# A change to a kernel

A Trainium2 kernel in raw Bass. Each change is traced through the code before it is run; then its result is given, and at the end why.

## The kernel

This version passes the check below. Parts that the changes do not touch are left out, as marked.

~~~python
from contextlib import ExitStack
import concourse.bass as bass
from concourse import mybir
F32 = mybir.dt.float32
F32R = mybir.dt.float32r
U8 = mybir.dt.uint8
BF16 = mybir.dt.bfloat16
ALU = mybir.AluOpType
ACT = mybir.ActivationFunctionType
AX = mybir.AxisListType
LN_EXP = "natural_log_exp_and_others"
P = 128
D = 512
DC = D // P
B = 8
L = 128
TOK = B * L
HALF = TOK // 2
HB = B // 2
H = 4
# ... lines 21 to 26 left out
CH = 1024
N_IN = 11
N_CONV = 6
IN_CHUNKS = (N_IN + 1) // 2
OUT_CHUNK = IN_CHUNKS
GU_CHUNK = OUT_CHUNK + 2
LOOP_CHUNK = GU_CHUNK + 2
RAW = 4
N_GROUP = NM
G0 = 2
HALF_K = DC // 2 * P
B12, B22, B11, B21, T1, T2, T3, T4 = range(8)
N_SET = 8
A11, A12, A22, S1, S2, S3, S4 = range(7)
PRODUCTS = ((A11, B11), (S2, T2), (S1, T1), (S3, T3), (S4, B22), (A22, T4), (A12, B21))
P1, P6, P5, P7, P3, P4, P2 = range(7)
WD_SET = tuple(moving for _, moving in PRODUCTS)
RING = (0, 1, 4, 5, 2, 3, 6, 7)
GATE_ORDER = (3, 1, 2, 0)
LAST_GATE, LAST_UP = N_GROUP - 2, N_GROUP - 1
POOL_WD = (0, 1, 2)
RAW_AT = 0
SETS_AT = RAW_AT + 2 * CH
STATION_AT = SETS_AT + N_SET * 2 * CH
SIDE_AT = STATION_AT + 7 * CH
ARENA = SIDE_AT + 4 * CH
SEQ = tuple((g, n) for g in range(G0, LAST_GATE) for n in range(7)) + (
    (LAST_GATE, P1), (LAST_GATE, P6), (LAST_GATE, P5), (LAST_GATE, P7), (LAST_UP, P1), (LAST_GATE, P3),
    (LAST_UP, P6), (LAST_GATE, P4), (LAST_UP, P5), (LAST_GATE, P2), (LAST_UP, P7), (LAST_UP, P3),
    (LAST_UP, P4), (LAST_UP, P2))
SEGS = ((0, 8), (8, 10), (10, 12), (12, 14))
END_SEGS = ((0, 8), (8, 9), (9, 10), (10, 11), (11, 14))
IN_ORDER = tuple((m, hf) for hf in range(2) for m in range(4)) \
    + tuple((m, hf) for m in range(4, N_IN) for hf in range(2))
# ... lines 61 to 66 stand in the diff
def raw_slot(n):
    return n % RAW if n < LOOP_CHUNK else (n - LOOP_CHUNK) % RAW
def group_load(g):
    return LOOP_CHUNK - G0 + g
def wd_load(i):
    return group_load(N_GROUP) + i
def base_load(i):
    return wd_load(NM // 2) + i
def landed(n):
    return 16 * sum(raw_slot(i) == raw_slot(n) for i in range(n + 1))
def made(g, n):
    return SEQ.index((g, n)) + 1
def group_made(g):
    return max(made(g, n) for n in range(7))
def build(nc, x, ctx, ctxT, wstream, conv_w, conv_b, a_log, d_skip, dt_bias, ln1_w, ln2_w,
          gate_lora, expert_bias, lora_b, out):
    es = ExitStack()
    with es:
        def sb(name, shape, dt=F32):
            return es.enter_context(nc.sbuf_tensor(name, shape, dt))
        def sem(name):
            return es.enter_context(nc.semaphore(name))
        arena = -(-nc.sbuf_base // 32) * 32
        sb("arena", [P, 4 * ARENA], U8)
        def at(name, word, shape, dt=F32):
            return nc.alloc_sbuf_tensor_at(name, shape, dt, offset=arena + 4 * word)
        sets_t = at("sets", SETS_AT, [P, N_SET * 2 * CH], F32R)
        setsS = sets_t[:, :].rearrange("p (m s c n) -> p m s c n", m=N_SET, s=2, c=2)
        wdS = sets_t[:, :].rearrange("p (m s n) -> p m s n", m=N_SET, s=2)
        colsT = sets_t[:, B22 * 2 * CH:B22 * 2 * CH + 2 * 2 * DC * HALF] \
            .rearrange("p (b s c t) -> p b s c t", b=2, s=2, c=DC)
        sets = at("sets_f32", SETS_AT, [P, N_SET * 2 * CH])[:, :] \
            .rearrange("p (m s c n) -> p m s c n", m=N_SET, s=2, c=2)
        station_t = at("station", STATION_AT, [P, 2 * 2 * NM * P], F32R)
        groupS = station_t[:, :].rearrange("p (b s n) -> p b s n", b=2, s=2)
        hidS = groupS
        yS = station_t[:, 0:3 * CH].rearrange("p (b s n) -> p b s n", b=3, s=2)
        ringS = station_t[:, 3 * CH:7 * CH].rearrange("p (b s n) -> p b s n", b=2, s=2)
        side_t = at("side", SIDE_AT, [P, 4 * CH], F32R)
        sideS = side_t[:, :].rearrange("p (s n) -> p s n", s=2)
        side = at("side_f32", SIDE_AT, [P, 4 * CH])
        raw = at("raw", RAW_AT, [P, RAW, CH])
# ... lines 109 to 115 stand in the diff
        part1 = (tmp[:, 4 * D:5 * D], tmp[:, 5 * D:6 * D])
        u2u3 = (tmp[:, 6 * D:7 * D], side[:, 4 * D:5 * D])
        u4 = (side[:, 5 * D:6 * D], side[:, 6 * D:7 * D])
        c22 = (side[:, 2 * D:3 * D], side[:, 3 * D:4 * D])
        szT = big[:, 0:4096].rearrange("p (h t) -> p h t", h=H)
        lb = big[0:3 * E * RANK, 0:D]
        cT = big[:, 4096:8192].rearrange("p (h t) -> p h t", h=H)
        xT = big[:, 8192:9216]
        bT = big[:, 9216:10240]
        dI = big[:, 10240:10752].rearrange("p (h q) -> p h q", h=H)
        dec = big[:, 10752:11776].rearrange("p (b h q) -> p b h q", b=2, h=H)
        negcs = big[0:H, 11776:12800]
        spare = big[:, 12800:13312].bitcast(BF16)
        sq_out = spare[:, 0:D]
        future = spare[:, D:2 * D].rearrange("p (h q) -> p h q", h=H)
        ln2r = big[:, 13824:14336]
        hid = big[:, :].rearrange("p (t n) -> p t n", t=B)
        hn = tmp[:, 0:1024].rearrange("p (b n) -> p b n", b=2)
        acc = tmp[:, 1024:2048].rearrange("p (b n) -> p b n", b=2)
        ln1row = acc[0:1, 0, :]
        dt_row = tmp[0:H, 2048:3072]
        sel = tmp[0:H, 3072:3584].rearrange("p (h q) -> p h q", h=H)
        u1 = tmp[:, 0:512]
        u2 = tmp[:, 512:1536].rearrange("p (b n) -> p b n", b=2)
        u3 = tmp[:, 1536:2048]
        qT = tmp[:, 2048:2560]
        u_last = qT
        x2T = tmp[:, 2560:3072]
        ex = tmp[:, 3072:3200]
        exT = tmp[:, 3200:3328]
        zm = tmp[:, 3328:3456]
        stats = tmp[:, 3456:3474].rearrange("p (k s) -> p k s", k=3)
        lg = tmp[:, 3488:3488 + 3 * E].rearrange("p (k e) -> p k e", k=3)
        idle = dec[:, 0, 0:2, :].bitcast(BF16)
# ... lines 150 to 156 stand in the diff
        cw = sb("cw", [P, N_CONV, 4])
        cb = sb("cb", [P, N_CONV])
        dsk = small[:, 5:5 + H]
        dtb = small[0:H, 2:3]
        alog = small[0:H, 3:4]
        expa = small[0:H, 4:5]
        ga = sb("ga", [P, DC, E + E * RANK])
        zmT = sb("zmT", [3 * E * RANK, P], F32R)
        lbS = sb("lbS", [3 * E * RANK, D], F32R)
        eb = sb("eb", [P, E])
        codes = sb("codes", [P, E])
        ssq = sb("ssq", [P, 2, B])
        rst = sb("rst", [P, 2, B])
        mv = small[:, 17:23].rearrange("p (k s) -> p k s", k=3)
        lrs = small[:, 9:12]
        sm = small[:, 12:15]
        gm = small[:, 15:17]
        LN1_BANK = 7
        bank = [es.enter_context(nc.psum_tensor(f"bank{i}", [P, D], F32)) for i in range(8)]
        x_in = [sem(f"x_in{t}") for t in range(B)]
        const_in, taps_in = sem("const_in"), sem("taps_in")
        ln1_in, ln1_ps = sem("ln1_in"), sem("ln1_ps")
        raw_in = [sem(f"raw_in{i}") for i in range(RAW)]
        ctx_in = [sem(f"ctx_in{i}") for i in range(2)]
        stored = sem("stored")
        pool_setup = sem("pool_setup")
        zm_clear = sem("zm_clear")
        vec_setup = sem("vec_setup")
        idle_ok = sem("idle_ok")
        expa_ok = sem("expa_ok")
        w_hi = sem("w_hi")
        w0_hi, w0_lo, dt_lo = sem("w0_hi"), sem("w0_lo"), sem("dt_lo")
        w_lo = sem("w_lo")
        sq1, lr1, rs1, hn1 = sem("sq1"), sem("lr1"), sem("rs1"), sem("hn1")
        hT_ps, hT_hi, hT_lo = sem("hT_ps"), sem("hT_hi"), sem("hT_lo")
# ... lines 192 to 197 stand in the diff
        y_hi, y_lo = sem("y_hi"), sem("y_lo")
        op_done, h_ok, hx_ok = sem("op_done"), sem("h_ok"), sem("hx_ok")
        sq2, lr2, rs2, hn2 = sem("sq2"), sem("lr2"), sem("rs2"), sem("hn2")
        h2_ps, h2_hi, h2_lo = sem("h2_ps"), sem("h2_hi"), sem("h2_lo")
        gu_done, sg_ok, hid_ok = sem("gu_done"), sem("sg_ok"), sem("hid_ok")
        h2_f32, t_lo_last = sem("h2_f32"), sem("t_lo_last")
        t_step, t_f32, t_hi, t_lo = sem("t_step"), sem("t_f32"), sem("t_hi"), sem("t_lo")
        g_sum, g_hi, g_lo = sem("g_sum"), sem("g_hi"), sem("g_lo")
        st_done, st_p1, st_u2, st_u4, st_u3 = sem("st_done"), sem("st_p1"), sem("st_u2"), sem("st_u4"), sem("st_u3")
        st_c22, st_c12, st_c21, st_c11 = sem("st_c22"), sem("st_c12"), sem("st_c21"), sem("st_c11")
        consumed = (st_p1, st_u2, st_c22, st_u3, st_c12, st_c21, st_c11)
        gate_ok, up11_ok, up_ok = sem("gate_ok"), sem("up11_ok"), sem("up_ok")
        wd_hi, wd_lo, wd_lo2 = sem("wd_hi"), sem("wd_lo"), sem("wd_lo2")
        bw_hi, bw_lo = sem("bw_hi"), sem("bw_lo")
        hid0_hi, hid0_lo = sem("hid0_hi"), sem("hid0_lo")
        lb_ok = sem("lb_ok")
        hid_hi, hid_lo, down_ps = sem("hid_hi"), sem("hid_lo"), sem("down_ps")
        ln_u, ln_st, ln_mv, ln_log, ln_rs, ln_out = (
            [sem(f"ln{i}_{what}") for i in (1, 2, 3)] for what in ("u", "st", "mv", "log", "rs", "out"))
        q_ps, q_ok, sc_ps, mx_ok, ex_ok = sem("q_ps"), sem("q_ok"), sem("sc_ps"), sem("mx_ok"), sem("ex_ok")
        rinv_ok, exT_ps, exT_ok, pv_ps = sem("rinv_ok"), sem("exT_ps"), sem("exT_ok"), sem("pv_ps")
        x2_ps, x2_ok, x2_hi, x2_lo = sem("x2_ps"), sem("x2_ok"), sem("x2_hi"), sem("x2_lo")
        route_ps, lg_step, z_step, zm_ok = sem("route_ps"), sem("lg_step"), sem("z_step"), sem("zm_ok")
        zmT_ps, zmT_ok, ffn_ps = sem("zmT_ps"), sem("zmT_ok"), sem("ffn_ps")
# ... lines 222 to 227 stand in the diff
            return slice(B12, B22 + 1) if t % 2 else slice(B11, B21 + 1)
        def h2_cols(t, part):
            return setsS[:, h2_sets(t), part, :, bass.ts(t // 2, P)]
        def h2_rows(t):
            if t < B - 2:
                first = T3 if t % 2 else T1
                return sets[:, first:first + 2, 0, :, bass.ts(2 if t < 2 else 3, P)]
            return tmp[:, bass.ds((4 + t - (B - 2)) * D, D)].rearrange("p (g c q) -> p g c q", g=2, c=2)
        def h2_bank(t):
            return 4 if t < B - 2 else t
        def h2_turned(t):
            return bank[h2_bank(t)][:, :].rearrange("p (g c q) -> p g c q", g=2, c=2)
        def classic(ab, odd, part, c):
            first = B12 if odd else B11
            return setsS[:, first + c // 2, part, c % 2, bass.ts(ab, HALF // 2)]
        def t_rows(i):
            return sets[:, T1:T4 + 1, 1, :, bass.ts(i, P)]
        def t_cols(i, part):
            return setsS[:, T1:T4 + 1, part, :, bass.ts(i, P)]
        def hid_block(m, odd):
            return hid.rearrange("p (i two) n -> p two i n", two=2)[:, odd, :, bass.ts(m, P)]
        def hid_half(m, ab):
            return hid[:, HB * ab:HB * (ab + 1), bass.ts(m, P)].rearrange("p (i two) n -> p two i n", two=2)
        def by_parity(ap):
            return ap.rearrange("p (two i n) -> p two i n", two=2, i=2)
        def product_bank(g, n):
            return bank[RING[SEQ.index((g, n)) % 8]][:, :]
        def wd(part, k):
            return wdS[:, WD_SET[k // 2], part, bass.ts(k % 2, D)]
# ... lines 257 to 260 left out
        def context(t):
            return (big[:, bass.ds(t * (NM * P), D)], big[:, bass.ds(t * (NM * P) + D, D)])
        @block.sync
        def _(sp):
            def load_chunk(n):
                sp.dma_start(raw[:, raw_slot(n), :], wstream[n]).then_inc(raw_in[raw_slot(n)], 16)
            def load_rows(t0, t1):
                for t in range(t0, t1):
                    sp.dma_start(rows[:, t, :], x[t]).then_inc(x_in[t], 16)
# ... lines 270 to 288 left out
            for g in range(G0, N_GROUP):
# ... lines 290 to 298 left out
                first = LOOP_CHUNK + 3 * (g // 2 - 1) + 1
                sp.dma_start(raw[:, raw_slot(n), :].rearrange("p (a n) -> p a n", a=2),
                             wstream[first:first + 2, :, bass.ts(g % 2, D)].rearrange("a p n -> p a n")) \
# ... lines 302 to 315 left out
            for i in range(2):
                n = base_load(i)
                wait_wd_lo(sp, NM // 2 - RAW + i)
                sp.dma_start(raw[:, raw_slot(n), :], wstream[LOOP_CHUNK + 3 * (NM // 2 - 1) + 1 + i]) \
                    .then_inc(raw_in[raw_slot(n)], 16)
            for t in range(B):
                sp.wait_ge(hid_lo, t + 1)
                if t >= 2:
                    sp.wait_ge(ctx_in[t % 2], 32 * (t // 2))
                keyT, key = context(t)
                sp.dma_start(keyT, ctxT[t]).then_inc(ctx_in[t % 2], 16)
                sp.dma_start(key, ctx[t]).then_inc(ctx_in[t % 2], 16)
            sp.wait_ge(stored, 16 * B)
        @block.gpsimd
        def _(pool):
            pool.memset(ident[:, :], 0.0).then_inc(pool_setup, 1)
            pool.memset(sel, 1.0).then_inc(pool_setup, 1)
            pool.wait_ge(pool_setup, 2)
            pool.affine_select(out=ident[:, :], in_=ident[:, :], compare_op=ALU.not_equal, fill=1.0,
                               base=0, pattern=[[-1, P]], channel_multiplier=1).then_inc(pool_setup, 1)
            pool.affine_select(out=sel, in_=sel, compare_op=ALU.is_equal, fill=0.0,
                               base=0, pattern=[[-1, H], [0, P]], channel_multiplier=1).then_inc(pool_setup, 1)
            pool.memset(future, 0.0).then_inc(pool_setup, 1)
            pool.wait_ge(pool_setup, 5)
            pool.tensor_copy(identb[:, :], ident[:, :]).then_inc(pool_setup, 1)
            pool.affine_select(out=future, in_=future, compare_op=ALU.is_ge, fill=FUTURE, base=0,
                               pattern=[[0, H], [1, L]], channel_multiplier=-1).then_inc(pool_setup, 1)
# ... lines 343 to 348 stand in the diff
            for q in range(2):
                q_ = bass.ts(q, D)
                pool.wait_ge(w0_hi, q + 1)
                pool.tensor_tensor(ringS[:, 0, 1, q_], raw[:, raw_slot(0), q_], ringS[:, 0, 0, q_].bitcast(F32),
                                   ALU.subtract).then_inc(w0_lo, 1)
                if q == 0:
                    pool.wait_ge(w0_lo, 1)
                    pool.tensor_copy(blocks(ringS[:, 0, 0, 0:D])[:, :, DT_LO:DT_LO + H],
                                     blocks(ringS[:, 0, 1, 0:D])[:, :, 0:H].bitcast(F32)).then_inc(dt_lo, 1)
            pool.wait_ge(w0_lo, 2)
# ... lines 359 to 364 stand in the diff
                    pool.wait_ge(lb_ok, 1)
                    third = slice(2 * E * RANK, 3 * E * RANK)
                    pool.tensor_tensor(lbS[third, :], lb[third, :], lbS[third, :].bitcast(F32), ALU.subtract) \
                        .then_inc(lb_ok, 1)
                    pool.wait_ge(lb_ok, 2)
            def skip(b):
                d = dec[:, b % 2, :, :]
                if b == 0:
                    pool.wait_ge(vec_setup, 2)
                pool.wait_ge(att_ok, H * (b + 1))
                pool.tensor_tensor(d, d, dI, ALU.add).then_inc(attd_ok, 1)
            def residual(b):
                pool.wait_ge(h_ok, b + 1)
                pool.tensor_tensor(rows[:, b, :], rows[:, b, :], acc[:, b % 2, :], ALU.add).then_inc(hx_ok, 1)
            def t_low(i):
                pool.wait_ge(t_hi, i + 1)
                pool.tensor_tensor(t_cols(i, 1), t_rows(i), t_cols(i, 0).bitcast(F32), ALU.subtract).then_inc(t_lo, 1)
            skip(0)
            for i in range(2):
                lo_part(OUT_CHUNK + i, sideS[:, 1, bass.ts(i, CH)], sideS[:, 0, bass.ts(i, CH)])
            skip(1)
            lo_part(GU_CHUNK, ringS[:, 0, 1, :], ringS[:, 0, 0, :])
            for b in range(B + 1):
                if b + 2 < B:
                    skip(b + 2)
                if b >= 1:
                    residual(b - 1)
                if b == 7:
                    lo_part(GU_CHUNK + 1, ringS[:, 1, 1, :], ringS[:, 1, 0, :])
            def weight_sums(g):
# ... lines 395 to 404 left out
                pool.tensor_tensor(s3, a11, a21, ALU.subtract).then_inc(g_sum, 1)
                pool.wait_ge(g_sum, 4 * i + 1)
                pool.tensor_tensor(s2, s1, a11, ALU.subtract).then_inc(g_sum, 1)
                pool.wait_ge(g_sum, 4 * i + 3)
                pool.tensor_tensor(s4, a12, s2, ALU.subtract).then_inc(g_sum, 1)
            def up_product(g, k, ready, value):
# ... lines 411 to 414 left out
                pool.tensor_tensor(hid_block(m, hf), blocks(sg[:, k, :]), blocks(value), ALU.mult).then_inc(up_ok, 1)
            def wd_low(j):
                n = wd_load(j)
                pool.wait_ge(wd_hi, j + 1)
                pool.tensor_tensor(wdS[:, WD_SET[j], 1, :], raw[:, raw_slot(n), :],
                                   wdS[:, WD_SET[j], 0, :].bitcast(F32), ALU.subtract).then_inc(wd_lo2, 1)
# ... lines 421 to 438 left out
        IN_BANK = [2 + n % 6 if n <= N_DVE_IP else (7, 2, 3, 4)[(n - N_DVE_IP - 1) % 4] for n in range(2 * N_IN)]
# ... lines 440 to 444 left out
        def three_pass(pe, ps, a_hi, a_lo, b_hi, b_lo, first, last):
            pe.matmul(ps, a_hi, b_lo, start=first, stop=False)
# ... lines 447 to 449 left out
        def _(pe):
            def turn_h(t):
# ... lines 452 to 454 left out
                for c in range(DC):
                    mm = pe.transpose(bank[t % 2][:, bass.ts(c, P)], hn[:, t % 2, bass.ts(c, P)], ident[:, :])
                mm.then_inc(hT_ps, 1)
            def in_proj(n, parts=1, part=0):
# ... lines 459 to 466 left out
                pe.wait_ge(hT_lo, HB * hf + (part + 1) * HB // parts)
                for before in range(n - 1, -1, -1):
                    if IN_BANK[before] == IN_BANK[n]:
                        if IN_ORDER[before][0] == 0:
                            pe.wait_ge(sp_sum, IN_ORDER[before][1] + 1)
                        elif before < N_DVE_IP:
                            pe.wait_ge(cv_tap, 3 * CONV_ORDER.index(IN_ORDER[before]) + 3)
                        else:
                            pe.wait_ge(z_done, before - N_DVE_IP + 1)
                        break
                w = ringS[:, (m // 2) % 2, :, bass.ts(m % 2, D)]
                q = bass.ts(part, width)
                for c in range(DC):
                    if m == 0:
                        for s in (1, 0):
                            mm = pe.matmul(bank[IN_BANK[n]][:, bass.ts(part, width)], w[:, 0, bass.ts(c, P)],
                                           colsT[:, hf, s, c, q], start=(c == 0 and s == 1), stop=(c == DC - 1 and s == 0))
                        continue
                    mm = three_pass(pe, bank[IN_BANK[n]][:, bass.ts(part, width)], w[:, 0, bass.ts(c, P)],
                                    w[:, 1, bass.ts(c, P)], colsT[:, hf, 0, c, q], colsT[:, hf, 1, c, q],
                                    c == 0, c == DC - 1)
                if part == parts - 1:
                    mm.then_inc(ip_done, 1)
            def scores_of(b):
                pe.wait_ge(cs_ok, b + 1)
                if b >= 2:
                    pe.wait_ge(dec_exp, H * (b - 1))
# ... lines 494 to 502 stand in the diff
                    pe.wait_ge(sp_relu, 2)
                else:
                    pe.wait_ge(xb_ok, b)
                pe.transpose(bank[5][:, 0:P], xT[:, tok(b)], ident[:, :])
                pe.transpose(bank[5][:, P:P + H], negcs[:, tok(b)], ident[0:H, 0:H])
                pe.transpose(bank[5][:, P + H:P + 2 * H], dt_row[:, tok(b)], ident[0:H, 0:H])
                if b >= 1:
                    pe.wait_ge(att_ok, H * b)
                pe.matmul(bank[6][:, :], bT[:, tok(b)], cT[:, :, tok(b)], start=True, stop=True).then_inc(s1_done, 1)
            def y_of(b):
                pe.wait_ge(attd_ok, b + 1)
                pe.wait_ge(xb_ok, b + 1)
                if b >= 1:
                    pe.wait_ge(y_gated, b)
                else:
                    pe.wait_ge(z_done, 6)
                pe.matmul(bank[7][:, :], xb[:, b % 2, 0:P], dec[:, b % 2, :, :], start=True, stop=True) \
                    .then_inc(y_ps, 1)
            def out_proj(b):
                if b == 0:
                    pe.wait_ge(w_lo, OUT_CHUNK + 2)
                    pe.wait_ge(z_done, 2 * H)
                pe.wait_ge(y_lo, b + 1)
                if b >= 2:
                    pe.wait_ge(h_ok, b - 1)
                for c in range(DC):
                    mm = three_pass(pe, bank[2 + b % 2][:, :],
# ... lines 530 to 532 left out
            def turn_h2(b):
# ... lines 534 to 537 left out
                for c in range(DC):
                    mm = pe.transpose(bank[bk][:, bass.ts(c, P)], acc[:, b % 2, bass.ts(c, P)], ident[:, :])
                mm.then_inc(h2_ps, 1)
            def half_block(par, ab, g, odd):
                for c in range(DC):
                    col = g * D + c * P
                    mm = three_pass(pe, bank[4 * par + 2 * ab + g][:, bass.ts(odd, HALF // 2)],
                                    ringS[:, par, 0, col:col + P], ringS[:, par, 1, col:col + P],
# ... lines 546 to 553 left out
            def keep_warm(count, bk, weights, values):
                for _ in range(count):
# ... lines 556 to 559 left out
            pe.wait_ge(vec_setup, 1)
            pe.wait_ge(ln1_in, 16)
            pe.matmul(bank[LN1_BANK][:, :], ones[0:1, :], ln1row, start=True, stop=True).then_inc(ln1_ps, 1)
            pe.wait_ge(pool_setup, 3)
# ... lines 564 to 579 left out
            for n in range(4, 2 * N_IN):
# ... lines 581 to 606 left out
            def strassen(g, n):
# ... lines 608 to 617 left out
                for c in range(2):
                    w = bass.ds(a * HALF_K + c * P, P)
# ... lines 620 to 663 left out
            def turn_x1(t):
                pe.wait_ge(ln_out[0], t + 1)
                for c in range(DC):
                    mm = pe.transpose(bank[2][:, bass.ts(c, P)], u1[:, bass.ts(c, P)], ident[:, :])
                mm.then_inc(q_ps, 1)
            def turn_halves(t, src, ready, banks, done):
                pe.wait_ge(ready, t + 1)
                for c in range(DC):
                    mm = pe.transpose(bank[banks[c // 2]][:, bass.ts(c % 2, P)], src[:, bass.ts(c, P)], ident[:, :])
# ... lines 673 to 684 left out
            def turn_ex(t):
                pe.wait_ge(ex_ok, t + 1)
                pe.transpose(bank[4][:, P:2 * P], ex, ident[:, :]).then_inc(exT_ps, 1)
# ... lines 688 to 691 left out
            def turn_x2(t, par):
                pe.wait_ge(ln_out[1], t + 1)
                for c in range(DC):
                    mm = pe.transpose(bank[3][:, bass.ts(c, P)], u2[:, par, bass.ts(c, P)], ident[:, :])
# ... lines 696 to 714 left out
            def turn_z(t):
                pe.wait_ge(zm_ok, t + 1)
                pe.transpose(bank[7][:, P:2 * P], zm, ident[:, :]).then_inc(zmT_ps, 1)
# ... lines 718 to 784 left out
        def _(act):
# ... lines 786 to 788 left out
            def ring_hi(n):
                if n >= 2:
                    act.wait_ge(ip_done, last_of_chunk(n - 2) + 1)
                hi_part(n, ringS[:, n % 2, 0, :])
# ... lines 793 to 800 left out
            def norm1_squares(t0, t1):
                for t in range(t0, t1):
# ... lines 803 to 805 left out
                    squares(0, t, rows[:, t, :], sq1)
            def norm1(t0, t1):
                norm1_squares(t0, t1)
                if t0 == 0:
                    act.wait_ge(vec_setup, 1)
# ... lines 811 to 814 left out
            def softplus_rest(hf):
                n = IN_ORDER.index((0, hf))
                act.wait_ge(ip_done, n + 1)
                act.activation(dt_row[:, half(hf)], bank[IN_BANK[n]][DT_LO:DT_LO + H, :], ACT.Copy).then_inc(sp_rest, 1)
            def softplus_abs(hf):
                n = IN_ORDER.index((0, hf))
                act.wait_ge(sp_sum, hf + 1)
                act.activation(negcs[:, half(hf)], dt_row[:, half(hf)], ACT.Abs, bias=dtb[:, 0:1]).then_inc(sp_abs, 1)
            def softplus(hf):
                v = negcs[:, half(hf)]
# ... lines 825 to 828 left out
            def conv_last_tap(i):
                m, n = CONV_ORDER[i][0] - 1, conv_product(i)
                act.wait_ge(ip_done, n + 1)
# ... lines 832 to 836 left out
            def z_silu(i):
                n = N_DVE_IP + i
                act.wait_ge(ip_done, n + 1)
# ... lines 840 to 842 left out
            def decay(b):
# ... lines 844 to 848 left out
                for h in range(H):
                    act.activation(dec[:, b % 2, h, :], bank[b % 2][:, bass.ts(h, L)], ACT.Exp,
# ... lines 851 to 858 left out
            def hi_of_h2(b):
                act.wait_ge(h2_ps, b + 1)
                if b == 0:
                    act.wait_ge(ip_done, 2 * N_IN)
# ... lines 863 to 876 left out
            def first_hi(q):
                q_ = bass.ts(q, D)
                act.wait_ge(raw_in[raw_slot(0)], 16)
                act.activation(ringS[:, 0, 0, q_], raw[:, raw_slot(0), q_], ACT.Copy).then_inc(w0_hi, 1)
# ... lines 881 to 924 left out
            for i in range(2):
                hi_part(OUT_CHUNK + i, sideS[:, 0, bass.ts(i, CH)])
            decay(1)
            for i in range(4, 2 * H):
                z_silu(i)
                if i == 5:
                    act.wait_ge(ip_done, last_of_chunk(IN_CHUNKS - 2) + 1)
                    hi_part(GU_CHUNK, ringS[:, 0, 0, :])
            act.preload_act_table_set(LN_EXP)
            for b in range(B + 1):
# ... lines 935 to 946 left out
                if b == 6:
                    hi_part(GU_CHUNK + 1, ringS[:, 1, 0, :])
# ... lines 949 to 999 left out
            def bw_high(i):
                n = base_load(i)
                act.wait_ge(raw_in[raw_slot(n)], landed(n))
                act.activation(sideS[:, 0, bass.ts(i, CH)], raw[:, raw_slot(n), :], ACT.Copy).then_inc(bw_hi, 1)
# ... lines 1004 to 1040 left out
            def split_hid(t, par, first_use=False):
                if not first_use:
                    act.wait_ge(down_ps, t - 1)
                act.activation(hidS[:, par, 0, :], big[:, bass.ds(t * (NM * P), NM * P)], ACT.Copy) \
# ... lines 1045 to 1051 left out
            def store(t, u=u3):
                act.wait_ge(ln_out[2], t + 1)
                act.dma_start(out[bass.ds(t, 1)].rearrange("a p n -> (a p) n"), u).then_inc(stored, 16)
# ... lines 1055 to 1099 left out
                tail(2 * j + 1, 1)
                tail(2 * j + 2, 0)
            last = B - 1
            rstd(0, last - 1)
            rstd(2, last - 3)
            copy_q(last - 1)
            copy_x2(last - 2)
            store(last - 3)
            exp_scores(last - 1)
            rstd(1, last - 1)
            rstd(0, last)
            copy_x2(last - 1)
            copy_halves(last, qT, q_ps, (2, 0), q_ok)
            copy_z(last - 2)
            exp_scores(last)
            rstd(1, last)
            copy_halves(last, x2T, x2_ps, (3, 5), x2_ok)
            copy_z(last - 1)
            rstd(2, last - 2)
            store(last - 2)
            copy_z(last)
            rstd(2, last - 1)
            rstd(2, last, slot=0)
            store(last - 1, u1)
            store(last, u_last)
        @block.vector
        def _(v):
# ... lines 1127 to 1132 stand in the diff
                if t >= 2:
                    v.wait_ge(hT_ps, t - 1)
                v.scalar_tensor_tensor(out=hn[:, t % 2, :], in0=rows[:, t, :], scalar=rst[:, 0, t:t + 1],
                                       in1=bank[LN1_BANK][:, :], op0=ALU.mult, op1=ALU.mult).then_inc(hn1, 1)
            def low(t, src, hi_ready, done):
                v.wait_ge(hi_ready, t + 1)
                v.tensor_tensor(token_cols(t, 1), blocks(src), token_cols(t, 0).bitcast(F32),
                                ALU.subtract).then_inc(done, 1)
            def low1(t):
                low(t, bank[t % 2][:, :], hT_hi, hT_lo)
            v.wait_ge(ln1_ps, 1)
            norm1(0)
            norm1(1)
            norm1(2)
            low1(0)
            norm1(3)
            for t in range(1, HB):
                low1(t)
            def softplus_sum(hf):
                n = IN_ORDER.index((0, hf))
                v.wait_ge(sp_rest, hf + 1)
                v.tensor_tensor(dt_row[:, half(hf)], bank[IN_BANK[n]][0:H, :], dt_row[:, half(hf)], ALU.add) \
                    .then_inc(sp_sum, 1)
            def softplus_relu(hf):
                v.wait_ge(sp_abs, hf + 1)
                v.tensor_scalar(dt_row[:, half(hf)], dt_row[:, half(hf)], dtb[:, 0:1], 0.0, ALU.add, ALU.max) \
                    .then_inc(sp_relu, 1)
            def time_steps(hf):
                h_ = half(hf)
                v.wait_ge(sp_ln, hf + 1)
                v.wait_ge(sp_relu, hf + 1)
                v.tensor_tensor(dt_row[:, h_], dt_row[:, h_], negcs[:, h_], ALU.add).then_inc(dt_ok, 1)
                v.wait_ge(dt_ok, hf + 1)
                v.wait_ge(expa_ok, 1)
# ... lines 1167 to 1173 stand in the diff
                src = bank[IN_BANK[conv_product(i)]][:, :].rearrange("p (b q) -> p b q", b=HB)
                dst = conv_out(i).rearrange("p (b q) -> p b q", b=HB)
                v.wait_ge(cv_init, i + 1)
                for s in range(1, 4):
                    if s > 1:
                        v.wait_ge(cv_tap, 3 * i + s - 1)
                    v.scalar_tensor_tensor(out=dst[:, :, s:L], in0=src[:, :, 0:L - s],
                                           scalar=cw[:, m, 3 - s:4 - s], in1=dst[:, :, s:L],
                                           op0=ALU.mult, op1=ALU.add).then_inc(cv_tap, 1)
            for t in range(HB, HB + 2):
                norm1(t)
            for t in range(HB, HB + 2):
                low1(t)
            for t in range(HB + 2, B):
                norm1(t)
            conv_taps(0)
            low1(HB + 2)
            low1(HB + 3)
            softplus_sum(0)
            conv_taps(1)
            softplus_relu(0)
            conv_taps(2)
            softplus_sum(1)
            for i in range(3, 2 * N_CONV):
                conv_taps(i)
                if i == 4:
                    softplus_relu(1)
            time_steps(0)
            v.wait_ge(pool_setup, 8)
            v.wait_ge(const_in, 16 * N_CONST)
            for h in range(H):
                mm = v.tensor_scalar(dI[:, h, :], ident[:, :], dsk[:, h:h + 1], None, ALU.mult)
            mm.then_inc(vec_setup, 1)
            time_steps(1)
            def att(b):
                v.wait_ge(dec_exp, H * (b + 1))
                for h in range(H):
                    v.scalar_tensor_tensor(out=dec[:, b % 2, h, :], in0=bank[6][:, bass.ts(h, L)],
                                           scalar=xb[:, b % 2, P + H + h:P + H + h + 1],
                                           in1=dec[:, b % 2, h, :], op0=ALU.mult, op1=ALU.mult).then_inc(att_ok, 1)
            def gate_y(b):
                v.wait_ge(y_ps, b + 1)
                if b == 0:
                    v.wait_ge(z_done, 2 * H)
                v.tensor_tensor(blocks(hn[:, b % 2, :]), blocks(bank[7][:, :]), szT[:, :, tok(b)], ALU.mult) \
                    .then_inc(y_gated, 1)
            def low_y(b):
                v.wait_ge(y_hi, b + 1)
                v.tensor_tensor(yS[:, b % 3, 1, :], hn[:, b % 2, :], yS[:, b % 3, 0, :].bitcast(F32), ALU.subtract) \
                    .then_inc(y_lo, 1)
            def low_h2(b):
                v.wait_ge(h2_hi, b + 1)
                v.tensor_tensor(h2_cols(b, 1), h2_turned(b), h2_cols(b, 0).bitcast(F32), ALU.subtract).then_inc(h2_lo, 1)
            def token_sums(i):
                even, odd, f = h2_rows(2 * i), h2_rows(2 * i + 1), t_rows(i)
                b11, b21, b12, b22 = even[:, 0, :, :], even[:, 1, :, :], odd[:, 0, :, :], odd[:, 1, :, :]
                v.wait_ge(h2_f32, 2 * i + 2)
                v.tensor_tensor(f[:, 0, :, :], b12, b11, ALU.subtract).then_inc(t_step, 1)
                v.tensor_tensor(f[:, 2, :, :], b22, b12, ALU.subtract)
                v.wait_ge(t_step, 2 * i + 1)
                v.tensor_tensor(f[:, 1, :, :], b22, f[:, 0, :, :], ALU.subtract).then_inc(t_step, 1)
                v.wait_ge(t_step, 2 * i + 2)
                v.tensor_tensor(f[:, 3, :, :], f[:, 1, :, :], b21, ALU.subtract).then_inc(t_f32, 1)
            def add_h(b):
                v.wait_ge(op_done, b + 1)
                if b >= 2:
                    v.wait_ge(h2_ps, b - 1)
                v.tensor_tensor(acc[:, b % 2, :], bank[2 + b % 2][:, :], rows[:, b, :], ALU.add).then_inc(h_ok, 1)
            def norm2(b):
                v.wait_ge(rs2, b + 1)
# ... lines 1244 to 1255 stand in the diff
                    norm2(b - 2)
                if b + 2 < B:
                    att(b + 2)
                if b >= 1:
                    add_h(b - 1)
                if b in (4, 6):
                    token_sums(b // 2 - 2)
            norm2(B - 1)
            low_h2(B - 2)
            token_sums(HB - 2)
            low_h2(B - 1)
            token_sums(HB - 1)
            def hidden(n, m, par, hf):
                v.wait_ge(sg_ok, n + 1)
                v.tensor_tensor(hid_half(m, hf), by_parity(hn[:, par, :]), by_parity(bank[4 * par + 2 * hf + 1][:, :]),
                                ALU.mult).then_inc(hid_ok, 1)
            def weight_lo(g):
                i, n, buf = g - G0, group_load(g), g % 2
                for k, (lo, hi) in enumerate(((0, D), (D, D + HALF_K))):
                    src = raw[:, raw_slot(n), 0:D] if k == 0 else raw[:, raw_slot(n), D + HALF_K:2 * D]
                    v.wait_ge(g_hi, 3 * i + k + 1)
                    v.tensor_tensor(groupS[:, buf, 1, lo:hi], src, groupS[:, buf, 0, lo:hi].bitcast(F32), ALU.subtract) \
                        .then_inc(g_lo, 1)
            def sums_lo(g, k):
                i, buf = g - G0, g % 2
                q = bass.ds(D + HALF_K + k * D, D)
                v.wait_ge(g_hi, 3 * (i + 1))
                if i == 0 and k == 1:
                    v.wait_ge(gu_done, 3)
                v.tensor_tensor(groupS[:, buf, 1, q], sums[:, bass.ts(k, D)], groupS[:, buf, 0, q].bitcast(F32),
                                ALU.subtract).then_inc(g_lo, 1)
# ... lines 1287 to 1289 left out
            def up_first(g):
                v.wait_ge(gate_ok, 4 * ((g - G0) // 2 + 1))
                v.wait_ge(st_c11, g - G0 + 1)
                v.tensor_tensor(hid_block(2 * (g // 2), 0), blocks(sg[:, 0, :]), blocks(part1[1]), ALU.mult)                     .then_inc(up11_ok, 1)
            def wd_low(j):
                n = wd_load(j)
                v.wait_ge(wd_hi, j + 1)
                v.tensor_tensor(wdS[:, WD_SET[j], 1, :], raw[:, raw_slot(n), :],
                                wdS[:, WD_SET[j], 0, :].bitcast(F32), ALU.subtract).then_inc(wd_lo, 1)
            def bw_low(i):
                n = base_load(i)
                v.wait_ge(bw_hi, i + 1)
                v.tensor_tensor(sideS[:, 1, bass.ts(i, CH)], raw[:, raw_slot(n), :],
                                sideS[:, 0, bass.ts(i, CH)].bitcast(F32), ALU.subtract).then_inc(bw_lo, 1)
            hidden(0, 0, 0, 0)
            v.wait_ge(t_hi, HB)
            v.tensor_tensor(t_cols(HB - 1, 1), t_rows(HB - 1), t_cols(HB - 1, 0).bitcast(F32), ALU.subtract) \
# ... lines 1307 to 1334 left out
            def make_c21(g):
                combine(g, P4, u2u3[g % 2], u2u3[g % 2], st_c21, ALU.subtract)
# ... lines 1337 to 1363 left out
            v.tensor_tensor(hidS[:, 0, 1, 0:(NM - 2) * P], big[:, 0:(NM - 2) * P],
                            hidS[:, 0, 0, 0:(NM - 2) * P].bitcast(F32), ALU.subtract).then_inc(hid0_lo, 1)
# ... lines 1366 to 1370 left out
            v.tensor_tensor(hid_block(NM - 1, 0), blocks(sg[:, 2, :]), blocks(u2u3[1]), ALU.mult)
# ... lines 1372 to 1374 left out
            v.tensor_tensor(hidS[:, 0, 1, (NM - 2) * P:NM * P], big[:, (NM - 2) * P:NM * P],
                            hidS[:, 0, 0, (NM - 2) * P:NM * P].bitcast(F32), ALU.subtract).then_inc(hid_lo, 1)
            wd_low(5)
            wd_low(6)
            def split_hid(t, par):
                v.wait_ge(hid_hi, t + 1)
                v.tensor_tensor(hidS[:, par, 1, :], big[:, bass.ds(t * (NM * P), NM * P)],
                                hidS[:, par, 0, :].bitcast(F32), ALU.subtract).then_inc(hid_lo, 1)
# ... lines 1383 to 1388 left out
            def normed(i, t, u, slot=None):
                k = i if slot is None else slot
                v.wait_ge(ln_rs[i], t + 1)
                v.tensor_scalar(u, u, mv[:, k, 0:1], lrs[:, k:k + 1], ALU.subtract, ALU.mult).then_inc(ln_out[i], 1)
            def route(t, bk=7):
# ... lines 1394 to 1398 left out
                v.scalar_tensor_tensor(out=lg[:, 1, :], in0=lg[:, 0, :], scalar=gm[:, 0:1], in1=codes[:, :],
                                       op0=ALU.is_equal, op1=ALU.mult).then_inc(lg_step, 1)
# ... lines 1401 to 1407 left out
                v.tensor_tensor(z.rearrange("p (e r) -> p e r", e=E),
                                bank[bk][:, E:E + er].rearrange("p (e r) -> p e r", e=E),
                                lg[:, 2, :].unsqueeze(2).broadcast_to([P, E, RANK]), ALU.mult).then_inc(z_step, 1)
                v.wait_ge(z_step, 2 * t + 1)
                v.tensor_copy(zm[:, 0:4 * er].rearrange("p (a b r) -> p a b r", a=2, b=2)[:, :, 0, :].bitcast(F32R),
                              z.unsqueeze(1).broadcast_to([P, 2, er])).then_inc(z_step, 1)
                v.wait_ge(z_step, 2 * t + 2)
                v.tensor_tensor(zm[:, er:2 * er].bitcast(F32R), z, zm[:, 0:er], ALU.subtract).then_inc(zm_ok, 1)
            def add_mlp(t, par):
                v.wait_ge(down_ps, t + 1)
                v.tensor_tensor(u1, bank[par][:, :], rows[:, bass.ds(t, 1), :].rearrange("p a n -> p (a n)"),
# ... lines 1419 to 1424 left out
            def split_x2(t):
# ... lines 1426 to 1428 left out
                v.tensor_tensor(x2S[:, 1, :], x2T, x2S[:, 0, :].bitcast(F32), ALU.subtract).then_inc(x2_lo, 1)
            def split_halves(t):
                for i in range(2):
# ... lines 1432 to 1435 left out
                    v.tensor_tensor(x2S[:, 1, bass.ts(i, 2 * P)], src, x2S[:, 0, bass.ts(i, 2 * P)].bitcast(F32),
                                    ALU.subtract).then_inc(x2_lo, 1)
# ... lines 1438 to 1440 left out
            def add_attention(t, par):
# ... lines 1442 to 1445 left out
                v.scalar_tensor_tensor(out=u2[:, par, :], in0=bank[5][:, :], scalar=sm[:, 2:3], in1=u1,
                                       op0=ALU.mult, op1=ALU.add).then_inc(ln_u[1], 1)
# ... lines 1448 to 1514 left out
def kernel(**inputs):
# ... lines 1516 to 1528 left out
    def pairs(blocks):
        return blocks.reshape(-1, 2, P, D).transpose(0, 2, 1, 3).reshape(-1, P, CH)
# ... lines 1531 to 1538 left out
    ins = {
        "x": get["x"], "ctx": ctx,
        "ctxT": ctx.transpose(0, 2, 1).reshape(B, DC, P, L).transpose(0, 2, 1, 3).reshape(B, P, D),
# ... lines 1542 to 1554 left out
    args.append(nc.dram_tensor("out", (B, L, D), F32, kind="ExternalOutput").ap())
# ... lines 1556 to 1558 left out
~~~

## The check

Each version is built for the chip and then run in the instruction-level simulator with its race detector on. The run must end, and the outputs must be finite and agree with the reference within bounds. A version can fail by a data race, a semaphore race, a deadlock, NaN or inf, wrong values, a read of memory that it has not written, or a refusal by the build. The simulator fills memory that was never written with NaN and refuses most reads of bytes that still belong to an earlier tile.

## Change 1, to the kernel above

~~~diff
--- before.py
+++ after.py
@@ -61,6 +61,8 @@
 CONV_ORDER = tuple((m, hf) for m, hf in IN_ORDER if 1 <= m <= N_CONV)
 N_TAPS = 4
 DT_LO = 32
+N_PART = 3
+ROWS3 = 2 * 32 + H
 N_CONST = 7
 def last_of_chunk(n):
     return max(i for i, (m, hf) in enumerate(IN_ORDER) if m // 2 == n)
@@ -109,7 +111,9 @@
         rawS = at("rawS", RAW_AT, [P, RAW * CH], F32R)
         x2S = rawS[:, CH:2 * CH].rearrange("p (s n) -> p s n", s=2)
         rows = sb("rows", [P, B, D])
+        big_at = -(-nc.sbuf_base // 32) * 32
         big = sb("big", [P, NM * TOK])
+        ones3 = nc.alloc_sbuf_tensor_at("ones3", [ROWS3, P], F32R, offset=big_at + 4 * 13312)
         tmp = sb("tmp", [P, 7 * D])
         sums = side[:, 0:CH]
         sg = tmp[:, 0:4 * D].rearrange("p (k n) -> p k n", k=4)
@@ -150,7 +154,8 @@
         xb = sb("xb", [P, 2, P + 2 * H])
         ident = sb("ident", [P, P])
         identb = sb("identb", [P, P], BF16)
-        ones = sb("ones", [H, P])
+        ones = sb("ones", [ROWS3, P])
+        hmask = sb("hmask", [ROWS3, H])
         small = sb("small", [P, 23])
         epsc = small[:, 0:1]
         onec = small[:, 1:2]
@@ -192,6 +197,7 @@
         ip_done, z_done = sem("ip_done"), sem("z_done")
         sp_rest, sp_sum, sp_abs, sp_relu, sp_exp, sp_ln = sem("sp_rest"), sem("sp_sum"), sem("sp_abs"), sem("sp_relu"), sem("sp_exp"), sem("sp_ln")
         dt_ok, a_ok, cs_ok = sem("dt_ok"), sem("a_ok"), sem("cs_ok")
+        cs3_clear, cs_part, cs_spread, hmask_ok = sem("cs3_clear"), sem("cs_part"), sem("cs_spread"), sem("hmask_ok")
         cv_init, cv_tap, cv_done = sem("cv_init"), sem("cv_tap"), sem("cv_done")
         s1_done, xb_ok, dec_exp = sem("s1_done"), sem("xb_ok"), sem("dec_exp")
         att_ok, attd_ok, y_ps, y_gated = sem("att_ok"), sem("attd_ok"), sem("y_ps"), sem("y_gated")
@@ -222,6 +228,17 @@
         block = es.enter_context(nc.Block())
         def tok(b):
             return bass.ts(b, L)
+        def set_words(m, first, count, rows=slice(0, P)):
+            return sets_t[rows, bass.ds(m * 2 * CH + first, count)]
+        cs3 = set_words(T3, 0, TOK, slice(0, ROWS3))
+        cs_lo = set_words(T3, TOK, TOK, slice(0, H))
+        cs_rest = sets[0:H, T2, 0, :, :].rearrange("p c n -> p (c n)")
+        def cs_rows(part):
+            return set_words(T3, 0, TOK, slice(32 * part, 32 * part + H))
+        def spread(b):
+            if b < 5:
+                return set_words(T4, (b - 2) * D, D, slice(0, ROWS3))
+            return ringS[0:ROWS3, 1, (b - 5) // 2, bass.ts((b - 5) % 2, D)]
         def token_cols(t, part):
             return colsT[:, t // HB, part, :, bass.ts(t % HB, P)]
         def h2_sets(t):
@@ -343,6 +360,8 @@
             for e in range(E):
                 mm = pool.memset(codes[:, e:e + 1], float(E - e))
             mm.then_inc(pool_setup, 1)
+            def spread_setup():
+                pool.memset(cs3.bitcast(F32), 0.0).then_inc(cs3_clear, 1)
             def lo_part(n, dst, hi):
                 pool.wait_ge(w_hi, n + 1)
                 pool.tensor_tensor(dst, raw[:, raw_slot(n), :], hi.bitcast(F32), ALU.subtract).then_inc(w_lo, 1)
@@ -359,6 +378,8 @@
             pool.sem_inc(w_lo, 1)
             for n in range(1, IN_CHUNKS):
                 lo_part(n, ringS[:, n % 2, 1, :], ringS[:, n % 2, 0, :])
+                if n == 1:
+                    spread_setup()
                 if n == 2:
                     pool.wait_ge(const_in, 16 * N_CONST)
                     pool.tensor_copy(lbS[:, :], lb[:, :]).then_inc(lb_ok, 1)
@@ -494,9 +515,13 @@
                 if b == 0:
                     pe.wait_ge(pool_setup, 8)
                 pe.matmul(bank[b % 2][:, :], identb[:, :], future, start=True, stop=False)
-                for h in range(H):
-                    pe.matmul(bank[b % 2][:, bass.ts(h, L)], sel[:, h, :], negcs[:, tok(b)],
-                              start=False, stop=(h == H - 1))
+                if b < 2:
+                    for h in range(H):
+                        pe.matmul(bank[b % 2][:, bass.ts(h, L)], sel[:, h, :], negcs[:, tok(b)],
+                                  start=False, stop=(h == H - 1))
+                else:
+                    pe.wait_ge(cs_spread, b - 1)
+                    pe.matmul(bank[b % 2][:, :], ones3[:, :], spread(b), start=False, stop=True)
                 pe.wait_ge(cv_done, 2 * N_CONV - 1 + b // HB)
                 if b == 0:
                     pe.wait_ge(cv_tap, 3 * 2 * N_CONV)
@@ -1127,6 +1152,7 @@
             v.memset(epsc[:, :], EPS)
             v.memset(idle, 0.0).then_inc(idle_ok, 1)
             v.memset(ones[:, :], 1.0)
+            v.memset(hmask[:, :], 0.0)
             v.memset(onec[:, :], 1.0).then_inc(vec_setup, 1)
             def norm1(t):
                 v.wait_ge(rs1, t + 1)
@@ -1167,7 +1193,7 @@
                 v.tensor_scalar(negcs[:, h_], dt_row[:, h_], expa[:, 0:1], None, ALU.mult).then_inc(a_ok, 1)
                 v.wait_ge(a_ok, hf + 1)
                 for b in range(HB * hf, HB * (hf + 1)):
-                    v.tensor_tensor_scan(negcs[:, tok(b)], ones[:, :], negcs[:, tok(b)], 0.0,
+                    v.tensor_tensor_scan(negcs[:, tok(b)], ones[0:H, :], negcs[:, tok(b)], 0.0,
                                          ALU.mult, ALU.add).then_inc(cs_ok, 1)
             def conv_taps(i):
                 m = CONV_ORDER[i][0] - 1
@@ -1244,12 +1270,43 @@
                 v.wait_ge(hx_ok, b + 1)
                 v.scalar_tensor_tensor(out=acc[:, b % 2, :], in0=acc[:, b % 2, :], scalar=rst[:, 1, b:b + 1],
                                        in1=ln2r, op0=ALU.mult, op1=ALU.mult).then_inc(hn2, 1)
+            def split_cs():
+                v.wait_ge(cs3_clear, 1)
+                v.wait_ge(pool_setup, 8)
+                v.wait_ge(vec_setup, 1)
+                for i in range(N_PART):
+                    rows_ = slice(32 * i, 32 * i + H)
+                    v.tensor_copy(hmask[rows_, :], ident[rows_, 32 * i:32 * i + H]).then_inc(hmask_ok, 1)
+                v.tensor_copy(ones3[:, :], ones[:, :]).then_inc(hmask_ok, 1)
+                v.wait_ge(cs_ok, B)
+                v.tensor_copy(cs_rows(0), negcs).then_inc(cs_part, 1)
+                v.wait_ge(cs_part, 1)
+                v.tensor_tensor(cs_rest, negcs, cs_rows(0).bitcast(F32), ALU.subtract).then_inc(cs_part, 1)
+                v.wait_ge(cs_part, 2)
+                v.tensor_copy(cs_lo, cs_rest).then_inc(cs_part, 1)
+                v.tensor_copy(cs_rows(1), cs_rest).then_inc(cs_part, 1)
+                v.wait_ge(cs_part, 4)
+                v.tensor_tensor(cs_rows(2), cs_rest, cs_lo.bitcast(F32), ALU.subtract).then_inc(cs_part, 1)
+            def spread_cs(b):
+                v.wait_ge(cs_part, 5)
+                v.wait_ge(hmask_ok, N_PART + 1)
+                if b == 5:
+                    v.wait_ge(ip_done, 2 * N_IN)
+                v.tensor_tensor(spread(b).rearrange("p (h q) -> p h q", h=H),
+                                cs3[:, tok(b)].bitcast(F32).unsqueeze(1).broadcast_to([ROWS3, H, L]),
+                                hmask[:, :].unsqueeze(2).broadcast_to([ROWS3, H, L]), ALU.mult).then_inc(cs_spread, 1)
+            split_cs()
             att(0)
+            spread_cs(2)
+            spread_cs(3)
             att(1)
+            spread_cs(4)
             for b in range(B + 1):
                 if b < B:
                     gate_y(b)
                     low_y(b)
+                if b < 3:
+                    spread_cs(5 + b)
                 if b >= 3:
                     low_h2(b - 3)
                 if b >= 2:
~~~

### Trace

1. Hunks in order.
 - Constants: N_PART=3, ROWS3=68.
 - `ones3`, F32R [68,128], is placed inside `big` at word 13312.
 - `ones` grows from 4 to 68 partitions; new `hmask` is [68,4].
 - Four semaphores: `cs3_clear`, `cs_part`, `cs_spread`, `hmask_ok`.
 - Views: `cs3` and `cs_lo` in set T3, `cs_rest` in T2, `spread(2..4)` in T4, `spread(5..7)` in ringS buffer 1.
 - Pool clears `cs3` after `lo_part(1)`.
 - PE, for b>=2, replaces four fp32 matmuls into bank[b%2] by one F32R matmul.
 - Vector gets the `hmask` memset, a scan over `ones[0:H, :]`, `split_cs`, and six `spread_cs` calls.

2. Place of `ones3`. `hid` views `big` as 8 rows of NM*128 words, and station holds 2*2*NM*P = 7*CH words, so NM=14 and `big` has 14336 words. `spare` ends at 13312 and `ln2r` begins at 13824. `ones3` covers 13312 to 13439, in the gap between the printed views. In `hid` the range is t=7, m=6 (12544+768=13312). That block belongs to the group loop, after all scores. `big_at` rounds the base to 32 as `arena` does. No printed view collides; omitted lines cannot be judged.

3. Space. ARENA = 2048+16384+7168+4096 = 29696 words = 118784 bytes. Adding `rows` 16384, `big` 57344 and `tmp` 14336 gives 206848.
 - Small tensors, rounded to 32 bytes: xb 1088, ident 512, identb 256, ones 512, small 96, cw 96, cb 32, zmT 512, lbS 2048, ssq 64, rst 64.
 - E and RANK are not printed. `zm[:, 0:4 * er]` fits 128 words, so er is at most 32. With er=32, ga is 576 for E=4 or 640 for E=8, and eb and codes are 32 each.
 - Total 212768 or 212832, and `hmask` adds 32: 212800 or 212864. The Trainium skill's SBUF page gives about 208 KiB usable, 212992 bytes. `ones` grows in partitions only, so its bytes per partition stay the same. The total of 212800 fits, narrowly, if no further tensor is omitted.

4. Do the temporary views hit live data in the sets? `colsT` starts at set 1 and has 2*2*4*512 = 8192 words, which is sets 1 to 4 (B22, B11, B21, T1). T2=5, T3=6 and T4=7 are outside it. `raw` reaches 4096 words, into set 0 only. In T3, `cs3` is words 0..1023 and `cs_lo` is 1024..2047 on rows 0:4. In T4, spread(2), (3), (4) take 0..511, 512..1023 and 1024..1535. All are inside a set of 2048 words.

5. Who writes these bytes before the first read? Pool clears all 68 rows of `cs3` and increments `cs3_clear`; Vector waits for it before writing rows 0:4, 32:36 and 64:68. `hmask` is zeroed before the memset carrying `vec_setup`, and `split_cs` waits `vec_setup` 1. It then copies `ident[32i:32i+4, 32i:32i+4]`, a 4 by 4 identity, after `pool_setup` 8. Rows between the parts are 0 in both operands, so no NaN enters. `ones3` is copied from 68 written rows. `spread_cs` waits `hmask_ok` 4 and `cs_part` 5, so PE's wait on `cs_spread` also covers `ones3`.

6. The split. `cs_part` goes 1 (high), 2 (rest), 3 (`cs_lo`), 4 (row block 1), 5 (row block 2), with waits at 1, 2 and 4 before the dependent reads. `cs_lo` duplicates the middle part at partition 0, so the last subtraction has both inputs starting at partition 0. Partitions 32 and 64 occur only as outputs, and in single-input copies. The inputs of `spread_cs` both start at 0. The hang condition of the Trainium skill's VectorE page, two SBUF inputs starting in different quadrants, is not met.

7. The arithmetic. Row 32*p+h of spread(b) holds part p of head h in columns h*128..h*128+127 and zero elsewhere. Summing 68 rows against ones gives high + middle + rest for column (h,q) on every output partition. The old `sel[:, h, :]` times `negcs` gave the same layout. Multiplying by 0 or 1 keeps the rounded parts, and three parts recover almost all of fp32. The output is 512 fp32, one bank. The bf16 `future` matmul opens with start=True over all 128 partitions and 512 columns, and the new one adds with start=False. Values hold.

8. Waits by hand. spread_cs(2) makes `cs_spread` 1; scores_of(2) waits 1, scores_of(4) waits 3, scores_of(7) waits 6. The calls run 2, 3, 4, 5, 6, 7 in order on one engine.
 - Can PE block Vector in a cycle? scores_of(2) stalls on spread_cs(2), which follows att(0); att(0) needs only block 0 scores. att(1) needs scores_of(1), which needs `att_ok` 4, already given.
 - scores_of(5) needs att(4), in trip b=2, while spread_cs(5) runs in trip 0. scores_of(7) needs att(6), in trip 4, while spread_cs(7) runs in trip 2. No cycle is printed.

9. ringS buffer 1 holds input chunk 5 (IN_CHUNKS=6). Is it overwritten under PE? `if b == 5: v.wait_ge(ip_done, 2 * N_IN)` waits for 22, one increment for each of 22 products. gate_y(0) has already waited `z_done` 8, so this cannot stall. Each spread has its own 512 words: part 0 first and second half, then part 1 first half.

10. Does the next owner of buffer 1 wait? ACT writes GU_CHUNK+1 there at `if b == 6`, and Pool writes the low part at b==7 after it. PE's last spread read is scores_of(7). Vector's att(7) stands in trip 5 and needs `dec_exp` 32, thus decay(7) on ACT. The exact place of decay(7) in ACT's loop is left out. A Vector-side chain exists if the omitted ACT lines for b=6 wait on work that follows trip 5; otherwise decay(7) before b==6 orders it on ACT. This is the least visible edge.

11. Do h2 rows land on T2..T4 too early? `h2_rows(0)` uses T1 and T2, after norm2(0) in trip 2, which follows spread_cs(7). `h2_rows(1)` uses T3 and T4, after norm2(1) in trip 3. That follows att(4) in trip 2, which waited for the exponentials made from scores_of(4), the last PE read of T4. `t_rows(0)` writes words 1024 and up in trip 4, later still. Closed.

12. `ones` elsewhere: the LN1 matmul takes `ones[0:1, :]` and the scan now takes `ones[0:H, :]`. No printed reader depends on its old height. The clear on Pool is SBUF only and waits on nothing new.

13. Forecast: no printed line gives a fault. The riskiest access is spread(7) in ringS buffer 1 against ACT's chunk write at b==6. It is ordered by the decay of block 7, whose line is omitted. Narrow space is the second risk. The change should pass.

Verdict before the run: it passes the check (chance of passing: 81 in 100).

### Result

The version passed the check.

## Why change 1 passed

A near version failed with a data race:

~~~text
RaceCondition: Serialization hazard (Pool instruction with Q7 core 2 reading SBUF partitions 32-47 then Pool instruction with Q7 core 0 reading SBUF partitions 32-47): the earlier instruction is Pool instruction #20 and engine Pool is only synchronized with Pool instructions through #19 when the current instruction issues; two Q7 cores both reading, or both writing, the same 16 SBUF partitions at the same time can corrupt data and hang the Pool engine (seen on trn2 hardware). Make the Pool engine wait for the earlier instruction's completion before it issues the current one.
Earlier instruction:
[cut]
~~~

From that version to this one:

~~~diff
--- before.py
+++ after.py
@@ -363,9 +363,4 @@
             def spread_setup():
                 pool.memset(cs3.bitcast(F32), 0.0).then_inc(cs3_clear, 1)
-                for i in range(N_PART):
-                    rows_ = slice(32 * i, 32 * i + H)
-                    pool.tensor_copy(hmask[rows_, :], ident[rows_, 32 * i:32 * i + H])
-                pool.wait_ge(vec_setup, 1)
-                pool.tensor_copy(ones3[:, :], ones[:, :]).then_inc(hmask_ok, 1)
             def lo_part(n, dst, hi):
                 pool.wait_ge(w_hi, n + 1)
@@ -1158,4 +1153,5 @@
             v.memset(idle, 0.0).then_inc(idle_ok, 1)
             v.memset(ones[:, :], 1.0)
+            v.memset(hmask[:, :], 0.0)
             v.memset(onec[:, :], 1.0).then_inc(vec_setup, 1)
             def norm1(t):
@@ -1276,7 +1272,12 @@
                                        in1=ln2r, op0=ALU.mult, op1=ALU.mult).then_inc(hn2, 1)
             def split_cs():
+                v.wait_ge(cs3_clear, 1)
+                v.wait_ge(pool_setup, 8)
+                v.wait_ge(vec_setup, 1)
+                for i in range(N_PART):
+                    rows_ = slice(32 * i, 32 * i + H)
+                    v.tensor_copy(hmask[rows_, :], ident[rows_, 32 * i:32 * i + H]).then_inc(hmask_ok, 1)
+                v.tensor_copy(ones3[:, :], ones[:, :]).then_inc(hmask_ok, 1)
                 v.wait_ge(cs_ok, B)
-                v.wait_ge(cs3_clear, 1)
-                v.wait_ge(hmask_ok, 1)
                 v.tensor_copy(cs_rows(0), negcs).then_inc(cs_part, 1)
                 v.wait_ge(cs_part, 1)
@@ -1289,4 +1290,5 @@
             def spread_cs(b):
                 v.wait_ge(cs_part, 5)
+                v.wait_ge(hmask_ok, N_PART + 1)
                 if b == 5:
                     v.wait_ge(ip_done, 2 * N_IN)
~~~

Vector, not Pool, does the copies that start at partitions 32 and 64: `v.tensor_copy(hmask[rows_, :], ident[rows_, 32 * i:32 * i + H])`. This is where the change could most easily have broken. Pool keeps only `pool.memset(cs3.bitcast(F32), 0.0)`, which starts at partition 0 and reads nothing.

The near version issued the same copies on Pool, with no wait after `lo_part(1)`. Its message gives the rule: two Q7 cores may not both read, or both write, the same 16 partitions without a wait on the earlier instruction. Cores count from the operand's start partition. A full-height instruction therefore reads partitions 32-47 with core 2, while the copy with `i` = 1 reads them with core 0. Instruction #20 is likely the subtraction of `lo_part(1)`, and the later one likely that copy; the message does not name the code lines.

The older Pool subtraction on `lbS[third, :]`, on a slice not starting at 0, is guarded by `pool.wait_ge(lb_ok, 1)`.

The move adds `v.wait_ge(pool_setup, 8)` for `ident` and `hmask_ok` at `N_PART + 1` before the spread. `v.memset(hmask[:, :], 0.0)` fills the rows between the parts. The near version lacked it, so its spread would have read unwritten rows (not run).

On a chip. No chip run of this version is shown, and a pass in the simulator leaves that open.

The trace in hindsight. The forecast was right. Step 5 carries most of it: cleared gaps, `pool_setup` 8 and `hmask_ok` 4. Step 12 passed over the real neighbour question; "SBUF only and waits on nothing new" is true but never tests which Q7 core touches which partitions.

Step 13 is false: "spread(7) in ringS buffer 1 against ACT's chunk write at b==6". spread(7) lies in part 1 (`(7 - 5) // 2` = 1), while ACT writes part 0, where spreads 5 and 6 lie. Part 1 is written by Pool's `lo_part` at `b == 7`, after skip(7) waited `att_ok` 32.

Steps 3 and 10 rested on left-out lines. The result settles space for the build, and the ring order for the simulator only.

To carry over. When small copies starting at partition 32 or 64 are added beside full-height Pool work, count each Q7 core from the operand's start partition and look for a wait on the earlier Pool instruction. If the copies move to Vector, recheck the waits for their inputs and who fills the rows between them.
